# The final 7x7 involution phase put under `tc.manual_schedule()`

A Trainium2 kernel in Tile, reviewed for correctness before it was run.

## The reference

~~~python
import numpy as np
import jax
import jax.numpy as jnp
def _softmax(x, axis=-1):
    return jax.nn.softmax(x, axis=axis)
def _gelu(x):
    return jax.nn.gelu(x, approximate=True)
def _silu(x):
    return jax.nn.silu(x)
def _sigmoid(x):
    return jax.nn.sigmoid(x)
def _layernorm(x, axis=-1, eps=1e-5):
    m = jnp.mean(x, axis=axis, keepdims=True)
    v = jnp.var(x, axis=axis, keepdims=True)
    return (x - m) / jnp.sqrt(v + eps)
def _scatter_add(tgt, idx, src, axis=0):
    return tgt.at[idx].add(src)
def _segment_sum(src, seg, n):
    return jax.ops.segment_sum(src, seg, n)
kernel_name = 'mk_conv_preact_d4_conv_nhwc256_289937'
def setup_inputs(seed: int = 0):
    np.random.seed(seed)
    _w = jnp.asarray
    def _rec_inputs():
        import jax
        import jax.numpy as jnp
        _gk = jax.random.key(seed)
        x = -0.0003929 + 0.9999 * jax.random.normal(jax.random.fold_in(_gk, 1), (16, 64, 64, 256), jnp.float32)
        return x
    x = _rec_inputs()
    def _L0_conv_setup():
        import jax, jax.numpy as jnp
        import numpy as np
        HEADS = 8
        DIM_HEAD = 32
        HIDDEN = HEADS * DIM_HEAD
        DIM = 256
        EPS = 1e-06
        key = jax.random.key(seed)
        k1, k2, k3 = jax.random.split(key, 3)
        b, h, w = (16, 64, 64)
        x = jax.random.normal(k1, (b, h, w, DIM), dtype=jnp.float32)
        Wqkv = jax.random.normal(k2, (DIM, 3 * HIDDEN), dtype=jnp.float32) * (1.0 / np.sqrt(DIM))
        Wout = jax.random.normal(k3, (HIDDEN, DIM), dtype=jnp.float32) * (1.0 / np.sqrt(HIDDEN))
        bout = jnp.zeros((DIM,), dtype=jnp.float32)
        ln_scale = jnp.ones((DIM,), dtype=jnp.float32)
        ln_bias = jnp.zeros((DIM,), dtype=jnp.float32)
        return {'x': x, 'Wqkv': Wqkv, 'Wout': Wout, 'bout': bout, 'ln_scale': ln_scale, 'ln_bias': ln_bias}
    _L0_conv_all = _L0_conv_setup()
    _L0_conv_in = {k: v for k, v in _L0_conv_all.items() if k in ('Wqkv', 'Wout', 'bout', 'ln_scale', 'ln_bias', )}
    del _L0_conv_all
    def _L1_conv_setup():
        import jax, jax.numpy as jnp
        import numpy as np
        from jax import lax
        B_, H_, W_, C_ = (32, 56, 56, 256)
        RED = 16
        STATE = 16
        EPS = 1e-05
        def _s6(m, A, d_w, d_b, B_w, B_b, C_w, C_b):
            delta = jax.nn.softplus(m @ d_w.T + d_b)
            Bm = m @ B_w.T + B_b
            Cm = m @ C_w.T + C_b
            dA = jnp.exp(delta[..., None] * A)
            dBx = (delta * m)[..., None] * Bm[:, :, None, :]
            a_t = jnp.moveaxis(dA, 1, 0)
            b_t = jnp.moveaxis(dBx, 1, 0)
            c_t = jnp.moveaxis(Cm[:, :, None, :], 1, 0)
            def step(h, abc):
                a, b, c = abc
                h = a * h + b
                y = jnp.sum(h * c, axis=-1)
                return (h, y)
            h0 = jnp.zeros_like(a_t[0])
            _, ys = lax.scan(step, h0, (a_t, b_t, c_t))
            return jnp.moveaxis(ys, 0, 1)
        key = jax.random.key(seed)
        ks = jax.random.split(key, 10)
        x = jax.random.normal(ks[0], (B_, H_, W_, C_), jnp.float32)
        ca_w1 = jax.random.normal(ks[1], (C_ // RED, C_), jnp.float32) * 0.05
        ca_w2 = jax.random.normal(ks[2], (C_, C_ // RED), jnp.float32) * 0.05
        lsa_w = jax.random.normal(ks[3], (7, 7, 2, 1), jnp.float32) * 0.05
        A = -jnp.exp(jax.random.normal(ks[4], (1, STATE), jnp.float32) * 0.5)
        d_w = jax.random.normal(ks[5], (1, 1), jnp.float32) * 0.5
        d_b = jnp.zeros((1,), jnp.float32)
        B_w = jax.random.normal(ks[6], (STATE, 1), jnp.float32) * 0.5
        B_b = jnp.zeros((STATE,), jnp.float32)
        C_w = jax.random.normal(ks[7], (STATE, 1), jnp.float32) * 0.5
        C_b = jnp.zeros((STATE,), jnp.float32)
        bn_gamma = jnp.ones((C_,), jnp.float32)
        bn_beta = jnp.zeros((C_,), jnp.float32)
        return dict(x=x, ca_w1=ca_w1, ca_w2=ca_w2, lsa_w=lsa_w, A=A, d_w=d_w, d_b=d_b, B_w=B_w, B_b=B_b, C_w=C_w, C_b=C_b, bn_gamma=bn_gamma, bn_beta=bn_beta)
    _L1_conv_all = _L1_conv_setup()
    _L1_conv_in = {k: v for k, v in _L1_conv_all.items() if k in ('ca_w1', 'ca_w2', 'lsa_w', 'A', 'd_w', 'd_b', 'B_w', 'B_b', 'C_w', 'C_b', 'bn_gamma', 'bn_beta', )}
    del _L1_conv_all
    def _L2_conv_setup():
        import jax, jax.numpy as jnp
        import numpy as np
        F = 256
        K = 3
        G = 16
        RR = 4
        BN_EPS = 0.001
        key = jax.random.key(seed)
        ks = jax.random.split(key, 8)
        C = 256
        Cr = F // RR
        KKG = K * K * G
        s = lambda k, sh, fan: jax.random.normal(k, sh, jnp.float32) * (1.0 / np.sqrt(fan))
        return {'x': jax.random.normal(ks[0], (4, 128, 128, C), jnp.float32), 'Wr': s(ks[1], (C, Cr), C), 'br': jnp.zeros((Cr,), jnp.float32), 'gamma': jnp.ones((Cr,), jnp.float32), 'beta': jnp.zeros((Cr,), jnp.float32), 'mean': jax.random.normal(ks[2], (Cr,), jnp.float32) * 0.1, 'var': jax.random.uniform(ks[3], (Cr,), jnp.float32, 0.5, 1.5), 'Ws': s(ks[4], (Cr, KKG), Cr), 'bs': jnp.zeros((KKG,), jnp.float32), 'Wi': s(ks[5], (C, F), C), 'bi': jnp.zeros((F,), jnp.float32)}
    _L2_conv_all = _L2_conv_setup()
    _L2_conv_in = {k: v for k, v in _L2_conv_all.items() if k in ('Wr', 'br', 'gamma', 'beta', 'mean', 'var', 'Ws', 'bs', 'Wi', 'bi', )}
    del _L2_conv_all
    def _L3_conv_setup():
        import jax, jax.numpy as jnp
        import numpy as np
        K = 7
        G = 16
        BN_EPS = 0.001
        key = jax.random.key(seed)
        ks = jax.random.split(key, 6)
        B, H, W, C = (4, 56, 56, 256)
        Cr = C // 4
        x = jax.random.normal(ks[0], (B, H, W, C), dtype=jnp.float32)
        w_reduce = jax.random.normal(ks[1], (C, Cr), dtype=jnp.float32) * (1.0 / np.sqrt(C))
        gamma = jnp.ones((Cr,), dtype=jnp.float32)
        beta = jnp.zeros((Cr,), dtype=jnp.float32)
        mean = jax.random.normal(ks[2], (Cr,), dtype=jnp.float32) * 0.1
        var = jax.random.uniform(ks[3], (Cr,), dtype=jnp.float32) + 0.5
        w_span = jax.random.normal(ks[4], (Cr, K * K * G), dtype=jnp.float32) * (1.0 / np.sqrt(Cr))
        b_span = jnp.zeros((K * K * G,), dtype=jnp.float32)
        return {'x': x, 'w_reduce': w_reduce, 'gamma': gamma, 'beta': beta, 'mean': mean, 'var': var, 'w_span': w_span, 'b_span': b_span}
    _L3_conv_all = _L3_conv_setup()
    _L3_conv_in = {k: v for k, v in _L3_conv_all.items() if k in ('w_reduce', 'gamma', 'beta', 'mean', 'var', 'w_span', 'b_span', )}
    del _L3_conv_all
    return {
        "x": x,
        "L0_conv_Wqkv": _L0_conv_in["Wqkv"],
        "L0_conv_Wout": _L0_conv_in["Wout"],
        "L0_conv_bout": _L0_conv_in["bout"],
        "L0_conv_ln_scale": _L0_conv_in["ln_scale"],
        "L0_conv_ln_bias": _L0_conv_in["ln_bias"],
        "L1_conv_ca_w1": _L1_conv_in["ca_w1"],
        "L1_conv_ca_w2": _L1_conv_in["ca_w2"],
        "L1_conv_lsa_w": _L1_conv_in["lsa_w"],
        "L1_conv_A": _L1_conv_in["A"],
        "L1_conv_d_w": _L1_conv_in["d_w"],
        "L1_conv_d_b": _L1_conv_in["d_b"],
        "L1_conv_B_w": _L1_conv_in["B_w"],
        "L1_conv_B_b": _L1_conv_in["B_b"],
        "L1_conv_C_w": _L1_conv_in["C_w"],
        "L1_conv_C_b": _L1_conv_in["C_b"],
        "L1_conv_bn_gamma": _L1_conv_in["bn_gamma"],
        "L1_conv_bn_beta": _L1_conv_in["bn_beta"],
        "L2_conv_Wr": _L2_conv_in["Wr"],
        "L2_conv_br": _L2_conv_in["br"],
        "L2_conv_gamma": _L2_conv_in["gamma"],
        "L2_conv_beta": _L2_conv_in["beta"],
        "L2_conv_mean": _L2_conv_in["mean"],
        "L2_conv_var": _L2_conv_in["var"],
        "L2_conv_Ws": _L2_conv_in["Ws"],
        "L2_conv_bs": _L2_conv_in["bs"],
        "L2_conv_Wi": _L2_conv_in["Wi"],
        "L2_conv_bi": _L2_conv_in["bi"],
        "L3_conv_w_reduce": _L3_conv_in["w_reduce"],
        "L3_conv_gamma": _L3_conv_in["gamma"],
        "L3_conv_beta": _L3_conv_in["beta"],
        "L3_conv_mean": _L3_conv_in["mean"],
        "L3_conv_var": _L3_conv_in["var"],
        "L3_conv_w_span": _L3_conv_in["w_span"],
        "L3_conv_b_span": _L3_conv_in["b_span"],
    }
def reference(x, L0_conv_Wqkv, L0_conv_Wout, L0_conv_bout, L0_conv_ln_scale, L0_conv_ln_bias, L1_conv_ca_w1, L1_conv_ca_w2, L1_conv_lsa_w, L1_conv_A, L1_conv_d_w, L1_conv_d_b, L1_conv_B_w, L1_conv_B_b, L1_conv_C_w, L1_conv_C_b, L1_conv_bn_gamma, L1_conv_bn_beta, L2_conv_Wr, L2_conv_br, L2_conv_gamma, L2_conv_beta, L2_conv_mean, L2_conv_var, L2_conv_Ws, L2_conv_bs, L2_conv_Wi, L2_conv_bi, L3_conv_w_reduce, L3_conv_gamma, L3_conv_beta, L3_conv_mean, L3_conv_var, L3_conv_w_span, L3_conv_b_span):
    import jax
    import jax.numpy as jnp
    def _L0_conv_ref(x, Wqkv, Wout, bout, ln_scale, ln_bias):
        import jax, jax.numpy as jnp
        import numpy as np
        HEADS = 8
        DIM_HEAD = 32
        HIDDEN = HEADS * DIM_HEAD
        DIM = 256
        EPS = 1e-06
        b, h, w, c = x.shape
        n = h * w
        qkv = jnp.einsum('bhwc,cf->bhwf', x, Wqkv)
        q, k, v = jnp.split(qkv, 3, axis=-1)
        q = q.reshape(b, -1, n, HEADS)
        k = k.reshape(b, -1, n, HEADS)
        v = v.reshape(b, -1, n, HEADS)
        q = jax.nn.softmax(q, axis=-3)
        k = jax.nn.softmax(k, axis=-2)
        q = q / jnp.sqrt(jnp.float32(DIM_HEAD))
        v = v / jnp.float32(n)
        context = jnp.einsum('bdnh,benh->bdeh', k, v)
        out = jnp.einsum('bdeh,bdnh->benh', context, q)
        out = out.reshape(b, h, w, HIDDEN)
        out = jnp.einsum('bhwc,cf->bhwf', out, Wout) + bout
        mu = jnp.mean(out, axis=-1, keepdims=True)
        var = jnp.mean(jnp.square(out - mu), axis=-1, keepdims=True)
        out = (out - mu) * jax.lax.rsqrt(var + EPS) * ln_scale + ln_bias
        return out
    def _L1_conv_ref(x, ca_w1, ca_w2, lsa_w, A, d_w, d_b, B_w, B_b, C_w, C_b, bn_gamma, bn_beta):
        import jax, jax.numpy as jnp
        import numpy as np
        from jax import lax
        B_, H_, W_, C_ = (32, 56, 56, 256)
        RED = 16
        STATE = 16
        EPS = 1e-05
        def _s6(m, A, d_w, d_b, B_w, B_b, C_w, C_b):
            delta = jax.nn.softplus(m @ d_w.T + d_b)
            Bm = m @ B_w.T + B_b
            Cm = m @ C_w.T + C_b
            dA = jnp.exp(delta[..., None] * A)
            dBx = (delta * m)[..., None] * Bm[:, :, None, :]
            a_t = jnp.moveaxis(dA, 1, 0)
            b_t = jnp.moveaxis(dBx, 1, 0)
            c_t = jnp.moveaxis(Cm[:, :, None, :], 1, 0)
            def step(h, abc):
                a, b, c = abc
                h = a * h + b
                y = jnp.sum(h * c, axis=-1)
                return (h, y)
            h0 = jnp.zeros_like(a_t[0])
            _, ys = lax.scan(step, h0, (a_t, b_t, c_t))
            return jnp.moveaxis(ys, 0, 1)
        Bn, H, W, C = x.shape
        avg = jnp.mean(x, axis=(1, 2))
        mx = jnp.max(x, axis=(1, 2))
        fc = lambda v: jax.nn.relu(v @ ca_w1.T) @ ca_w2.T
        ca_gate = jax.nn.sigmoid(fc(avg) + fc(mx))[:, None, None, :]
        xc = x * ca_gate
        m = jnp.mean(xc, axis=-1, keepdims=True).reshape(Bn, H * W, 1)
        y = _s6(m, A, d_w, d_b, B_w, B_b, C_w, C_b).reshape(Bn, H, W, 1)
        ma = xc * jax.nn.sigmoid(y)
        feat = jnp.concatenate([jnp.mean(xc, axis=-1, keepdims=True), jnp.max(xc, axis=-1, keepdims=True)], axis=-1)
        s = lax.conv_general_dilated(feat, lsa_w, (1, 1), 'SAME', dimension_numbers=('NHWC', 'HWIO', 'NHWC'))
        sa = xc * jax.nn.sigmoid(s)
        x2 = ma + sa
        mean = jnp.mean(x2, axis=(0, 1, 2))
        var = jnp.var(x2, axis=(0, 1, 2))
        out = (x2 - mean) * lax.rsqrt(var + EPS) * bn_gamma + bn_beta
        return jax.nn.relu(out)
    def _L2_conv_ref(x, Wr, br, gamma, beta, mean, var, Ws, bs, Wi, bi):
        import jax, jax.numpy as jnp
        import numpy as np
        F = 256
        K = 3
        G = 16
        RR = 4
        BN_EPS = 0.001
        B, H, W, _ = x.shape
        KK = K * K
        r = jnp.einsum('bhwc,cd->bhwd', x, Wr) + br
        r = jax.nn.relu((r - mean) * jax.lax.rsqrt(var + BN_EPS) * gamma + beta)
        w = jnp.einsum('bhwd,dk->bhwk', r, Ws) + bs
        w = w.reshape(B, H, W, G, KK)[:, :, :, :, None, :]
        xi = jnp.einsum('bhwc,cf->bhwf', x, Wi) + bi
        pad = (K - 1) // 2
        xp = jnp.pad(xi, ((0, 0), (pad, pad), (pad, pad), (0, 0)))
        patches = jnp.stack([xp[:, i:i + H, j:j + W, :] for i in range(K) for j in range(K)], axis=3)
        patches = patches.reshape(B, H, W, G, F // G, KK)
        out = jnp.sum(w * patches, axis=-1)
        return out.reshape(B, H, W, F)
    def _L3_conv_ref(x, w_reduce, gamma, beta, mean, var, w_span, b_span):
        import jax, jax.numpy as jnp
        import numpy as np
        K = 7
        G = 16
        BN_EPS = 0.001
        B, H, W, C = x.shape
        Cg = C // G
        r = jnp.einsum('bhwc,cd->bhwd', x, w_reduce)
        r = jax.nn.relu((r - mean) * (gamma / jnp.sqrt(var + BN_EPS)) + beta)
        kgen = jnp.einsum('bhwd,de->bhwe', r, w_span) + b_span
        kgen = kgen.reshape(B, H, W, G, K * K)
        p = (K - 1) // 2
        xp = jnp.pad(x, ((0, 0), (p, p), (p, p), (0, 0)))
        patches = jnp.stack([xp[:, i:i + H, j:j + W, :] for i in range(K) for j in range(K)], axis=3)
        patches = patches.reshape(B, H, W, K * K, G, Cg)
        out = jnp.einsum('bhwgk,bhwkgc->bhwgc', kgen, patches)
        return out.reshape(B, H, W, C)
    def _gn(v, G=32, eps=1e-5):
        B_, H_, W_, C_ = v.shape
        g = v.reshape(B_, H_, W_, G, C_ // G)
        m = jnp.mean(g, axis=(1, 2, 4), keepdims=True)
        s = jnp.var(g, axis=(1, 2, 4), keepdims=True)
        return ((g - m) / jnp.sqrt(s + eps)).reshape(v.shape)
    def _ln_c(v, eps=1e-6):
        m = jnp.mean(v, axis=-1, keepdims=True)
        s = jnp.var(v, axis=-1, keepdims=True)
        return (v - m) / jnp.sqrt(s + eps)
    def _ln_t(v, eps=1e-5):
        m = jnp.mean(v, axis=-1, keepdims=True)
        s = jnp.var(v, axis=-1, keepdims=True)
        return (v - m) / jnp.sqrt(s + eps)
    def _to_tokens(v):
        B_, H_, W_, C_ = v.shape
        return v.reshape(B_, H_ * W_, C_)
    def _from_tokens(t, like):
        return t.reshape(like.shape)
    x = x + _L0_conv_ref(_gn(x), L0_conv_Wqkv, L0_conv_Wout, L0_conv_bout, L0_conv_ln_scale, L0_conv_ln_bias)
    x = x + _L1_conv_ref(_gn(x), L1_conv_ca_w1, L1_conv_ca_w2, L1_conv_lsa_w, L1_conv_A, L1_conv_d_w, L1_conv_d_b, L1_conv_B_w, L1_conv_B_b, L1_conv_C_w, L1_conv_C_b, L1_conv_bn_gamma, L1_conv_bn_beta)
    x = x + _L2_conv_ref(_gn(x), L2_conv_Wr, L2_conv_br, L2_conv_gamma, L2_conv_beta, L2_conv_mean, L2_conv_var, L2_conv_Ws, L2_conv_bs, L2_conv_Wi, L2_conv_bi)
    x = x + _L3_conv_ref(_gn(x), L3_conv_w_reduce, L3_conv_gamma, L3_conv_beta, L3_conv_mean, L3_conv_var, L3_conv_w_span, L3_conv_b_span)
    return x
~~~

## The kernel before

This version passed the check below.

Parts that the change does not touch are left out, as marked.

~~~python
from contextlib import ExitStack
import numpy as np
import concourse.bass as bass
import concourse.tile as tile
from concourse import mybir
from concourse._compat import with_exitstack
F32 = mybir.dt.float32
AF = mybir.ActivationFunctionType
ALU = mybir.AluOpType
AX = mybir.AxisListType
PSUM = bass.MemoryType.PSUM
P = 128
C = 256
HW = 64
NT = HW * HW
NCH = 8
CT = 512
NB = 32
GN_EPS = 1e-5
LN_EPS = 1e-6
BN1_EPS = 1e-5
BN_EPS = 1e-3
PW = HW + 2
PR = HW // 2 + 2
TR, TC = 3, 8
NTR, NTC = 22, HW // TC
TILE_IN = (TR + 6) * (TC + 6)
TILE_OUT = TR * TC
SPAN = P + (TR - 1) * (TC + 6) + TC - 1
# ... lines 30 to 33 left out
def network(ctx: ExitStack, tc: tile.TileContext, a: dict, out: bass.AP):
    nc = tc.nc
    NI = a["x"].shape[0]
    cp = ctx.enter_context(tc.tile_pool(name="const", bufs=1))
    small = ctx.enter_context(tc.tile_pool(name="small", bufs=3))
    dram = ctx.enter_context(tc.tile_pool(name="dram", bufs=1, space=bass.MemoryType.DRAM))
    def const(name, shape, src=None):
        t = cp.tile(shape, F32, tag=name, name=name)
        if src is not None:
            nc.sync.dma_start(out=t, in_=src)
        return t
    gates = ExitStack()
    gp = gates.enter_context(tc.tile_pool(name="gates", bufs=1))
    def gconst(name, shape):
        return gp.tile(shape, F32, tag=name, name=name)
# ... lines 49 to 59 left out
    gm3 = const("gm3", [P, NI, 2])
    rs3 = const("rs3", [P, NI, 2])
    bnp = gconst("bnp", [P, 2, 2])
    x1_d = dram.tile([NI, 2, P, NT], F32, tag="x1_d", name="x1_d")
    x_d = dram.tile([NI, NCH, P, 2, CT], F32, tag="x_d", name="x_d")
    fac_d = dram.tile([NI * NB, P], F32, tag="fac_d", name="fac_d")
    x2_d = dram.tile([NI, NCH, P, 2, CT], F32, tag="x2_d", name="x2_d")
    x3_d = dram.tile([NI, NT, C], F32, tag="x3_d", name="x3_d")
    c3_d = dram.tile([NI, P, 2, NT], F32, tag="c3_d", name="c3_d")
    strips = dram.tile([NI, 2, HW + 9, TC + 6, NTC, P], F32, tag="strips", name="strips")
    def inv_sqrt(dst, var, eps):
        n = dst.shape[-1]
        v = small.tile([P, n], F32, tag=f"isq{n}", name="isq")
# ... lines 73 to 79 left out
    def group_norm(stats, pool):
        mv = small.tile([P, 2, 2], F32, tag="gn_mv", name="gn_mv")
# ... lines 82 to 84 left out
        pg = pool.tile([P, CT], F32, tag="sm", name="pg")
        nc.tensor.matmul(pg[:, 0:2], lhsT=gmat, rhs=mv[:, :, 0], start=True, stop=True)
        gm = small.tile([P, 2], F32, tag="gn_m", name="gn_m")
        nc.vector.tensor_copy(gm, pg[:, 0:2])
        dev = small.tile([P, 2], F32, tag="gn_d", name="gn_d")
# ... lines 90 to 93 left out
        pv = pool.tile([P, CT], F32, tag="sm", name="pv")
        nc.tensor.matmul(pv[:, 0:2], lhsT=gmat, rhs=dev, start=True, stop=True)
        rstd = small.tile([P, 2], F32, tag="gn_r", name="gn_r")
# ... lines 97 to 111 left out
    with ExitStack() as st:
        pc = st.enter_context(tc.tile_pool(name="a_const", bufs=1))
        def aconst(name, shape, src=None):
            t = pc.tile(shape, F32, tag=name, name=name)
            if src is not None:
                nc.sync.dma_start(out=t, in_=src)
            return t
        wq = aconst("wq", [P, 2, 768], a["wqkv"].rearrange("(h p) f -> p h f", p=P))
        wo = aconst("wo", [P, 2, C], a["wout"].rearrange("(h p) f -> p h f", p=P))
        bout = aconst("bout", [P, C], a["bout"].partition_broadcast(P))
        for v in (wo[:, 0], wo[:, 1], bout):
            mean = small.tile([P, 1], F32, tag="wmean", name="wmean")
# ... lines 124 to 132 left out
        slots = st.enter_context(tc.tile_pool(name="a_slots", bufs=8))
        wk = st.enter_context(tc.tile_pool(name="a_work", bufs=2))
        tr = st.enter_context(tc.tile_pool(name="a_tr", bufs=3, space=PSUM))
        mm = st.enter_context(tc.tile_pool(name="a_mm", bufs=2, space=PSUM))
        sm = st.enter_context(tc.tile_pool(name="a_sm", bufs=1, space=PSUM))
        st0, gn0, qkv, ctx_m, om, st1, mxs = {}, {}, {}, {}, {}, {}, {}
        loaded, stores = {}, []
        def load(kind, i, ch):
            if kind == "xin":
                t = []
                for k in range(2):
                    t.append(wk.tile([P, 2, C], F32, tag="xin", name="xin", bufs=4))
                    t0 = ch * CT + k * 256
                    nc.sync.dma_start(
                        out=t[k], in_=a["x"][i, t0 : t0 + 256, :].rearrange("(d p) c -> p d c", p=P)
                    )
            else:
                tag = "xn" if kind == "xn" else "x1"
                t = wk.tile([P, 2, CT], F32, tag=tag, name=kind, bufs=2 if kind == "xn" else 4)
                src = x_d[i, ch]
                if kind == "xm":
                    src = x1_d[i, :, :, ch * CT : (ch + 1) * CT].rearrange("h p t -> p h t")
                nc.sync.dma_start(out=t, in_=src)
            loaded[kind, i, ch] = t
        def entered(i, ch):
            if ch == 0:
                for h in range(2):
                    for r0, n in ((0, 3), (67, 6)):
                        nc.sync.dma_start(
                            out=strips[i, h, r0 : r0 + n].rearrange("r w t c -> (r w) (t c)"),
                            in_=a["zero"][0 : n * (TC + 6), :],
                        )
                    for tj, c0 in ((0, 0), (NTC - 1, TC + 3)):
                        nc.sync.dma_start(
                            out=strips[i, h, 3:67, c0 : c0 + 3, tj, :],
                            in_=a["zero"][0:HW, 0 : 3 * P].rearrange("r (w c) -> r w c", w=3),
                        )
                st0[i] = wk.tile([P, 2, NCH, 6], F32, tag="st0", name="st0")
            xin = loaded.pop(("xin", i, ch))
            xc = wk.tile([P, 2, CT], F32, tag="x1", name="xc", bufs=4)
            for h in range(2):
                pt = tr.tile([P, CT], F32, tag="tr", name="pt")
# ... lines 175 to 179 left out
                nc.vector.bn_stats(st0[i][:, h, ch, :], pt)
            stores.append((x_d[i, ch], xc))
            if ch == NCH - 1:
                chains.append(norm0(i))
        def norm0(i):
            _, gm, rstd = yield from group_norm(st0.pop(i), sm)
            nb = small.tile([P, 2], F32, tag="gn_b", name="gn_b")
            nc.vector.tensor_tensor(nb, gm, rstd, ALU.mult)
# ... lines 188 to 190 left out
        def normalised0(i, hf, ch):
            xn = loaded.pop(("xn", i, ch))
            normalised(xn, xn, *gn0[i])
            normal[i, hf, ch] = xn
        def attended(i, hf, ch, between):
            if ch == 0:
                qa = slots.tile([P, 32, NB, 4], F32, tag="slot", name="qa")
                ka = slots.tile([P, 32, NB, 4], F32, tag="slot", name="ka")
                va = slots.tile([P, 32, 129], F32, tag="slot", name="va")
                nc.gpsimd.memset(va[:, :, 128:129], 1.0)
                qkv[i, hf] = (qa, ka, va)
            qa, ka, va = qkv[i, hf]
            xn = normal.pop((i, hf, ch))
            for dp in range(2):
                pq = mm.tile([P, 2, CT], F32, tag="mm", name="pq")
# ... lines 206 to 229 left out
        def tree_max(parts, halves):
            t = wk.tile([P, 1024], F32, tag="y", name="mx", bufs=3)
# ... lines 232 to 238 left out
        def context(i, hf):
# ... lines 240 to 247 left out
            pk = sm.tile([P, CT], F32, tag="sm", name="pk")
            nc.tensor.transpose(pk[:, 0:P], t[:, 0:P], ident)
            kmc = small.tile([P, 1], F32, tag="kmc", name="kmc")
            nc.vector.tensor_reduce(kmc, pk[:, 0:P], AX.X, ALU.max)
            diag = wk.tile([P, P], F32, tag="diag", name="diag")
            nc.vector.tensor_scalar(diag, ident, kmc, None, ALU.mult)
            yield
            pb = sm.tile([P, CT], F32, tag="sm", name="pb")
# ... lines 256 to 264 left out
            pctx = sm.tile([P, CT], F32, tag="sm", name="pctx")
# ... lines 266 to 270 left out
            rz = small.tile([P, 1], F32, tag="rz", name="rz")
            nc.vector.reciprocal(rz, pctx[:, 128:129])
            cs = wk.tile([P, 132], F32, tag="cs", name="cs")
            nc.vector.scalar_tensor_tensor(cs[:, 0:P], pctx[:, 0:P], rz, hmask, ALU.mult, ALU.mult)
            nc.vector.tensor_copy(cs[:, P:132], hsum)
            ctx_m[i, hf] = cs
        def weighted(i, hf):
            qa = qkv[i, hf][0]
# ... lines 279 to 290 left out
            parts = [qa[:, jh * 16 : (jh + 1) * 16] for jh in range(2)]
            for jh, part in enumerate(parts):
                nc.gpsimd.tensor_tensor(
                    part,
# ... lines 295 to 302 left out
            om[i, hf] = slots.tile([P, NB, 32, 4], F32, tag="slot", name="o")
        def output(i, hf, jg):
            qa = qkv[i, hf][0]
            pt = tr.tile([P, CT], F32, tag="tr", name="pt")
# ... lines 307 to 310 left out
            qT = wk.tile([P, CT], F32, tag="t", name="qT", bufs=4)
            nc.scalar.copy(qT, pt)
            yield
            cs, o = ctx_m[i, hf], om[i, hf]
            po = mm.tile([P, 2, CT], F32, tag="mm", name="po")
            pov = po[:, :, 0:264].rearrange("p b (j e) -> p b j e", j=2)
            for q in range(4):
                nc.tensor.matmul(
                    pov[:, q // 2, q % 2], lhsT=qT[:, q * P : (q + 1) * P], rhs=cs,
                    start=True, stop=True,
                )
            rq = small.tile([P, 2, 2, 4], F32, tag="rq", name="rq")
# ... lines 323 to 330 left out
        def projected0(i, ch):
            if ch == 0:
                st1[i] = wk.tile([P, 2, NCH, 6], F32, tag="st1", name="st1")
                mxs[i] = wk.tile([P, 2, NCH], F32, tag="mxs", name="mxs")
            x1 = loaded.pop(("x1", i, ch))
            oT = []
            for hf in range(2):
                pt = tr.tile([P, CT], F32, tag="tr", name="pt")
# ... lines 339 to 344 left out
                t = wk.tile([P, CT], F32, tag="t", name="oT", bufs=4)
                nc.scalar.copy(t, pt)
                oT.append(t)
            yield
            py = mm.tile([P, 4, C], F32, tag="mm", name="py")
# ... lines 350 to 355 left out
            y = wk.tile([P, 4, C], F32, tag="y", name="y", bufs=3)
            nc.vector.tensor_tensor(y, py, bout.unsqueeze(1).broadcast_to([P, 4, C]), ALU.add)
            ss = small.tile([P, 4], F32, tag="ss", name="ss")
            sq = wk.tile([P, C], F32, tag="sq", name="sq", bufs=1)
# ... lines 360 to 362 left out
            rsy = small.tile([P, 4], F32, tag="rsy", name="rsy")
# ... lines 364 to 367 left out
            for h in range(2):
                pt = tr.tile([P, CT], F32, tag="tr", name="pt")
# ... lines 370 to 373 left out
                t = wk.tile([P, CT], F32, tag="t", name="yT", bufs=4)
# ... lines 375 to 381 left out
                nc.vector.bn_stats(st1[i][:, h, ch, :], x1[:, h])
            stores.append(
                (x1_d[i, :, :, ch * CT : (ch + 1) * CT].rearrange("h p t -> p h t"), x1)
            )
            if ch == NCH - 1:
                chains.append(gate1(i))
        def gate1(i):
            mv, gm, rstd = yield from group_norm(st1.pop(i), sm)
            av = small.tile([P, 2, 2], F32, tag="av", name="av")
            nc.vector.tensor_copy(av[:, :, 0], mv[:, :, 0])
            nc.vector.tensor_reduce(av[:, :, 1], mxs.pop(i), AX.X, ALU.max)
            for h in range(2):
                nc.vector.tensor_scalar(
# ... lines 395 to 398 left out
            ph = sm.tile([P, CT], F32, tag="sm", name="ph")
# ... lines 400 to 403 left out
            hr = small.tile([16, 2], F32, tag="hr", name="hr")
            nc.vector.tensor_scalar(hr, ph[0:16, 0:2], 0.0, None, ALU.max)
            hs = small.tile([16, 1], F32, tag="hs", name="hs")
            nc.vector.tensor_tensor(hs, hr[:, 0:1], hr[:, 1:2], ALU.add)
            yield
            pg = sm.tile([P, CT], F32, tag="sm", name="pgate")
# ... lines 410 to 413 left out
            gate = small.tile([P, 2], F32, tag="gate", name="gate")
# ... lines 415 to 419 left out
        def mapped(i, ch):
            xc = loaded.pop(("xm", i, ch))
            affine(xc, xc, i)
            px = mm.tile([P, 4, C], F32, tag="mm", name="px")
# ... lines 424 to 431 left out
        def jobs(n):
# ... lines 433 to 437 left out
            if at(i):
                todo.append(("q", i, hf, t))
            if hf == 0:
                if at(i + 1):
                    todo.append(("xin", i + 1, t))
            elif at(i - 1):
                todo.append(("x1", i - 1, t))
            if at(i - 2) and (t >= 2 if hf == 0 else t < 2):
                todo.append(("xm", i - 2, (t - 2) % NCH))
            return todo
        PARTS = ((), (), (0,), (1,), (2,), (3,), (4, 5), (6, 7))
# ... lines 449 to 454 left out
        for ch in range(NCH):
            load("xin", 0, ch)
            entered(0, ch)
            for dst, src in stores:
                nc.sync.dma_start(out=dst, in_=src)
            stores.clear()
        while chains:
# ... lines 462 to 465 left out
        for n in range(2 * NCH * (NI + 1) + NCH + 2):
# ... lines 467 to 469 left out
            for dst, src in done:
                nc.sync.dma_start(out=dst, in_=src)
            loads(n + 1)
            if t == 0 and 0 <= before[0] < NI:
                chains.append(context(*before))
            if t == 1 and 0 <= before[0] < NI:
                chains.append(weighted(*before))
            todo = {job[0]: job[1:] for job in jobs(n)}
            parts = [output(*before, jg) for jg in PARTS[t]] if 0 <= before[0] < NI else []
# ... lines 479 to 510 left out
            step()
            if t == NCH - 1 and 0 <= before[0] < NI:
                del qkv[before], ctx_m[before]
                if m >= 3 and m % 2:
                    for k in range(2):
                        om.pop((m // 2 - 1, k), None)
    with ExitStack() as st:
        pc = st.enter_context(tc.tile_pool(name="s_const", bufs=1))
        wk = st.enter_context(tc.tile_pool(name="s_work", bufs=3))
        tr = st.enter_context(tc.tile_pool(name="s_tr", bufs=2, space=PSUM))
        mm = st.enter_context(tc.tile_pool(name="s_mm", bufs=2, space=PSUM))
        sm = st.enter_context(tc.tile_pool(name="s_sm", bufs=2, space=PSUM))
        def sconst(name, shape, src=None):
            t = pc.tile(shape, F32, tag=name, name=name)
            if src is not None:
                nc.sync.dma_start(out=t, in_=src)
            return t
        bng = sconst("bng", [P, 2], a["bn_gamma"])
# ... lines 529 to 535 left out
        with tc.tile_pool(name="s_conv", bufs=1) as pcv:
            bmask = pcv.tile([P, 7, HW], F32, tag="bmask", name="bmask")
            nc.sync.dma_start(out=bmask, in_=a["bmask"])
            lsa = pcv.tile([P, 7, 7, 2], F32, tag="lsa", name="lsa")
            nc.sync.dma_start(
                out=lsa.rearrange("p i j c -> p (i j c)"), in_=a["lsa_w"].partition_broadcast(P)
            )
            band = pcv.tile([P, 7, 2, HW], F32, tag="band", name="band")
            term = pcv.tile([P, 7, 2, HW], F32, tag="term", name="term")
# ... lines 545 to 566 left out
        psc = sm.tile([P, NI, NB], F32, tag="sm", name="psc")
# ... lines 568 to 590 left out
        ysc = sconst("ysc", [P, NI, NB])
        last = {}
        for ch in range(NCH):
            for b in range(0, NI, 8):
                n = min(8, NI - b)
                pr = tr.tile([P, CT], F32, tag="tr", name="pr")
# ... lines 597 to 601 left out
                rows = wk.tile([40, CT], F32, tag="rows", name="rows")
                nc.scalar.copy(rows[0 : 5 * n], pr[0 : 5 * n, :])
                pa = tr.tile([P, CT], F32, tag="tr", name="pa")
                pbc = mm.tile([P, 2, CT], F32, tag="mm", name="pbc")
                for k, dst in enumerate((pa, pbc[:, 0, :], pbc[:, 1, :])):
                    nc.tensor.matmul(
                        dst, lhsT=w40[0 : 5 * n, k, :], rhs=rows[0 : 5 * n], start=True, stop=True
                    )
                da = wk.tile([P, CT], F32, tag="da", name="da")
                nc.scalar.activation(da, pa, AF.Exp)
                hst = wk.tile([P, CT], F32, tag=f"hst{b}", name="hst", bufs=2)
                nc.vector.tensor_tensor_scan(
                    hst, da, pbc[:, 0, :],
                    0.0 if b not in last else last[b][:, CT - 1 : CT],
                    ALU.mult, ALU.add,
                )
                last[b] = hst
                hc = wk.tile([P, CT], F32, tag="hc", name="hc")
                nc.vector.tensor_tensor(hc, hst, pbc[:, 1, :], ALU.mult)
                pys = tr.tile([P, CT], F32, tag="tr", name="pys")
# ... lines 622 to 633 left out
        for k in range(0, NI * NB, P):
            n = min(P, NI * NB - k)
            pt = tr.tile([P, CT], F32, tag="tr", name="pt")
# ... lines 637 to 639 left out
            fr = wk.tile([P, P], F32, tag="fr", name="fr")
            nc.scalar.copy(fr[0:n], pt[0:n, 0:P])
            nc.sync.dma_start(out=fac_d[k : k + n, :], in_=fr[0:n])
        facr = fac_d.rearrange("(i d) p -> i (d p)", i=NI)
        for i in range(NI):
            st2 = wk.tile([P, 2, NCH, 6], F32, tag="st2", name="st2")
            for ch in range(NCH):
                tk = slice(ch * CT, (ch + 1) * CT)
                x1 = wk.tile([P, 2, CT], F32, tag="x1", name="x1", bufs=4)
                nc.sync.dma_start(out=x1, in_=x1_d[i, :, :, tk].rearrange("h p t -> p h t"))
                pf = wk.tile([P, CT], F32, tag="pf", name="pf", bufs=4)
                nc.sync.dma_start(out=pf, in_=facr[i, tk].partition_broadcast(P))
                for h in range(2):
                    nc.vector.scalar_tensor_tensor(
# ... lines 654 to 683 left out
    def folded(pool, name, mean, var, gamma, beta, shift):
        v = pool.tile([P, 5], F32, tag=f"{name}_v", name="v")
        for n, src in enumerate((mean, var, gamma, beta, shift)):
            if src is None:
                nc.vector.memset(v[:, n : n + 1], 0.0)
            else:
                for k in range(2):
                    nc.sync.dma_start(out=v[k * 64 : k * 64 + 64, n : n + 1], in_=a[src])
        sb = pool.tile([P, 3], F32, tag=f"{name}_sb", name="sb")
        nc.vector.tensor_scalar(v[:, 1:2], v[:, 1:2], BN_EPS, None, ALU.add)
# ... lines 694 to 700 left out
    def scaled(pool, psum, w, rstd, gm, n, tag):
        t = pool.tile([P, 2, n], F32, tag=tag, name=tag)
        for h in range(2):
            nc.vector.tensor_scalar(t[:, h], w[:, h], rstd[:, h : h + 1], None, ALU.mult)
        pm = psum.tile([P, CT], F32, tag="sm", name="pm")
# ... lines 706 to 713 left out
    with ExitStack() as st:
        pc = st.enter_context(tc.tile_pool(name="b_const", bufs=1))
        wk = st.enter_context(tc.tile_pool(name="b_work", bufs=2))
        xs_p = st.enter_context(tc.tile_pool(name="b_xs", bufs=6))
        pd_p = st.enter_context(tc.tile_pool(name="b_pd", bufs=2))
        tr = st.enter_context(tc.tile_pool(name="b_tr", bufs=2, space=PSUM))
        sm = st.enter_context(tc.tile_pool(name="b_sm", bufs=1, space=PSUM))
        pwp = st.enter_context(tc.tile_pool(name="b_pw", bufs=3, space=PSUM))
        acc = st.enter_context(tc.tile_pool(name="b_acc", bufs=2, space=PSUM))
        gmb = {}
        def bconst(name, shape, src=None):
            t = pc.tile(shape, F32, tag=name, name=name)
            if src is not None:
                nc.sync.dma_start(out=t, in_=src)
            return t
        wr2 = bconst("wr2", [P, 2, 64], a["Wr"].rearrange("(h p) f -> p h f", p=P))
        wi = bconst("wi", [P, 2, C], a["Wi"].rearrange("(h p) f -> p h f", p=P))
        bi = bconst("bi", [P, 2], a["bi"])
        ws = bconst("ws", [65, 144])
        nc.sync.dma_start(out=ws[0:64, :], in_=a["Ws"])
        nc.sync.dma_start(out=ws[64:65, :], in_=a["bs"])
        sb2 = folded(pc, "l2", "L2_mean", "L2_var", "L2_gamma", "L2_beta", "br")
        pad = bconst("pad", [P, 2, PR, PW, 2])
# ... lines 737 to 739 left out
        for b in range(2):
            rt = bconst(f"rt{b}", [65, CT])
            nc.vector.memset(rt[64:65, :], 1.0)
            rts.append(rt)
        segments = involution_segments()
        st0, st3, gn2 = {}, {}, {}
        loaded, stores = [], []
        def load(name, shape, *parts, bufs=2):
            t = wk.tile(shape, F32, tag=name, name=name, bufs=bufs)
            for dst, src in parts:
                nc.sync.dma_start(out=dst(t), in_=src)
            loaded.append((name, t))
        def taken(name):
            n = [k for k, _ in loaded].index(name)
            return loaded.pop(n)[1]
        def load_layer1(i, rc):
            tks = [slice(g * 2048 + rc * 256, g * 2048 + rc * 256 + 256) for g in range(2)]
# ... lines 757 to 769 left out
        def end_of_layer1(i, rc):
            if rc == 0:
                st0[i] = wk.tile([P, 2, NCH, 6], F32, tag="st0", name="st0")
            x1, pf = taken("x1"), taken("pf")
            zs = [wk.tile([P, 2, 256], F32, tag="z", name="z", bufs=1), pf]
            for h, z in enumerate(zs):
                nc.vector.scalar_tensor_tensor(
                    z, x1[:, h], gm1[:, i, h : h + 1], pf, ALU.subtract, ALU.mult
                )
            yield
            x2 = wk.tile([P, 2, CT], F32, tag="x2", name="x2")
            for h, z in enumerate(zs):
                nc.scalar.activation(
                    z, z, AF.Relu, bias=bnp[:, 1, h : h + 1], scale=ab[:, 0, i, h : h + 1]
# ... lines 784 to 786 left out
                )
            stores.append((x2_d[i, rc], x2))
            yield
            for h in range(2):
                nc.vector.bn_stats(st0[i][:, h, rc, :], x2[:, h])
            if rc == NCH - 1:
                chains.append(norm2(i))
        def norm2(i):
            _, gm, rstd = yield from group_norm(st0.pop(i), sm)
            wrs = wk.tile([P, 2, 64], F32, tag="wrs", name="wrs")
            w = wk.tile([P, 2, C], F32, tag="wis", name="wis")
# ... lines 798 to 801 left out
            pm = sm.tile([P, CT], F32, tag="sm", name="pm")
# ... lines 803 to 809 left out
            b2 = small.tile([64, 1], F32, tag="b2", name="b2")
            nc.vector.tensor_scalar(b2, pm[0:64, 2:3], sb2[0:64, 2:3], sb2[0:64, 1:2], ALU.mult, ALU.add)
            bis = small.tile([P, 2], F32, tag="bis", name="bis")
            nc.vector.tensor_tensor(bis, bi, pm[:, 0:2], ALU.subtract)
            gn2[i] = (wrs, b2, w, bis)
        def projected(i, rc):
            _, _, w, bis = gn2[i]
            x2 = taken("x2p")
            for fh in range(2):
                px = tr.tile([P, CT], F32, tag="tr", name="px")
# ... lines 820 to 833 left out
        def reduced2(i, rc):
# ... lines 835 to 837 left out
            pr = sm.tile([P, CT], F32, tag="sm", name="pr")
# ... lines 839 to 844 left out
        def weights(rt, oh):
            pw = pwp.tile([P, 4, 72], F32, tag="pw", name="pw")
# ... lines 847 to 852 left out
        def patches(i, rc, between):
            xs = []
            for j in range(3):
                t = xs_p.tile([P, 6, C + 8], F32, tag="xs", name="xs")
                for e in range(0, 6, 2):
                    pt = tr.tile([P, 2, C], F32, tag="tr", name="pt")
# ... lines 859 to 865 left out
                if j:
                    nc.scalar.copy(xs[-1][:, :, C:], t[:, :, 0:8])
                xs.append(t)
                if j == 0:
                    between()
            nc.scalar.copy(xs[2][:, 0:5, C:], xs[0][:, 1:6, 0:8])
            return xs
        ON_PE = 1
        def residual(x2):
            los = []
            for oh in range(2):
                lo = acc.tile([P, 4, P], F32, tag="acc", name="lo")
                los.append(lo)
                n = 0 if oh else ON_PE
                for r in [*range(n, 4), *range(n)]:
# ... lines 881 to 886 left out
        def products(oh, pw, xs):
            pd = pd_p.tile([P, 4, P, 9], F32, tag="pd", name="pd")
# ... lines 889 to 910 left out
        def turned(i, rc, x3):
            c3 = wk.tile([P, 2, 2, 256], F32, tag="c3", name="c3", bufs=2)
            for oh in range(2):
                pt = tr.tile([P, 4, P], F32, tag="tr", name="pt")
# ... lines 915 to 920 left out
            for g in range(2):
                stores.append((x3n[g][:, rc * 4 : rc * 4 + 4], x3[g:P:2]))
            for h in range(2):
                stores.append((
                    c3_d[i, :, h].rearrange("p (g t) -> p g t", g=2)[
                        :, :, rc * 256 : rc * 256 + 256
# ... lines 927 to 930 left out
        def statistics3(i, rc, c3):
            if rc == 0:
                st3[i] = wk.tile([P, 2, NCH, 6], F32, tag="st3", name="st3")
            for oh in range(2):
                nc.vector.bn_stats(st3[i][:, oh, rc, :], c3[:, oh].rearrange("p g t -> p (g t)"))
            if rc == NCH - 1:
                chains.append(norm3(i))
        def norm3(i):
            _, gm, rstd = yield from group_norm(st3.pop(i), sm)
            nc.vector.tensor_copy(gm3[:, i, :], gm)
            nc.vector.tensor_copy(rs3[:, i, :], rstd)
            gmb[i] = wk.tile([P, C], F32, tag="gmb", name="gmb", bufs=1)
            dg = wk.tile([P, 2, P], F32, tag="dg", name="dg", bufs=1)
# ... lines 944 to 946 left out
            pb = sm.tile([P, CT], F32, tag="sm", name="pb")
# ... lines 948 to 951 left out
        def centred(i, rc):
# ... lines 953 to 956 left out
            for g in range(2):
                r0 = 3 + 32 * g + 4 * rc
                for tj in range(NTC):
                    lo, hi = max(0, tj * TC - 3), min(HW, tj * TC + TC + 3)
                    c0 = lo - tj * TC + 3
                    for h in range(2):
                        stores.append((
                            strips[i, h, r0 : r0 + 4, c0 : c0 + hi - lo, tj, :].rearrange(
                                "r w c -> w r c"
# ... lines 966 to 968 left out
        LAG = (0, 9, 17, 27)
        TURNS = NI * NCH + LAG[3]
# ... lines 971 to 984 left out
        for n in range(TURNS):
# ... lines 986 to 989 left out
            for dst, src in done:
                nc.sync.dma_start(out=dst, in_=src)
            nxt_cen = jobs(n + 1)[3]
            if nxt_cen:
# ... lines 994 to 1000 left out
            if inv:
                w1 = weights(now[1], 1)
                x3 = wk.tile([P, 4, C], F32, tag="x3", name="x3", bufs=3)
            step()
            def prepare():
                x2r, rt = reduced2(*nxt)
                ahead = [x2r, rt]
                ahead.append(patches(*nxt, lambda: ahead.append(weights(rt, 0))))
                return ahead
            if nxt and nxt[1]:
                ahead = prepare()
            step()
# ... lines 1013 to 1025 left out
            step()
            if nxt and not nxt[1]:
                ahead = prepare()
            if inv:
# ... lines 1030 to 1040 left out
        for dst, src in stores:
            nc.sync.dma_start(out=dst, in_=src)
    gates.close()
    with ExitStack() as st:
        pc = st.enter_context(tc.tile_pool(name="c_const", bufs=1))
        wk = st.enter_context(tc.tile_pool(name="c_work", bufs=2))
        wm_p = st.enter_context(tc.tile_pool(name="c_wm", bufs=4))
        sm = st.enter_context(tc.tile_pool(name="c_sm", bufs=2, space=PSUM))
        wg = st.enter_context(tc.tile_pool(name="c_wg", bufs=3, space=PSUM))
        def cconst(name, shape, src=None):
            t = pc.tile(shape, F32, tag=name, name=name)
            if src is not None:
                nc.sync.dma_start(out=t, in_=src)
            return t
        wr3 = cconst("wr3", [P, 2, 64], a["w_reduce"].rearrange("(h p) f -> p h f", p=P))
# ... lines 1056 to 1059 left out
        spanb = cconst("spanb", [P, 16 * TILE_OUT], a["spanb"])
        gpar = cconst("gpar", [P, 2], a["gpar"])
        sb3 = folded(pc, "l3", "L3_mean", "L3_var", "L3_gamma", "L3_beta", None)
        rt = cconst("rt3", [P, TR, TC, NTR, NTC])
        nc.gpsimd.memset(rt, 0.0)
        red = {}
        def load_reduced(tp, i):
            nr = min(2 * TR, HW - tp * TR)
            c3 = wk.tile([P, 2, 2 * TR * HW], F32, tag="c3", name="c3")
            nc.sync.dma_start(
                out=c3[:, :, 0 : nr * HW], in_=c3_d[i, :, :, tp * TR * HW : (tp * TR + nr) * HW]
            )
            return c3
        def reduced(i, tp, c3):
            if tp == 0:
                w, pm = scaled(
                    wk, sm, wr3t.rearrange("p h k f -> p h (k f)"), rs3[:, i], gm3[:, i], P, "wr"
                )
                b3 = small.tile([P, 1], F32, tag="b3", name="b3")
                nc.vector.tensor_scalar(b3, pm[:, 0:1], sb3[:, 2:3], sb3[:, 1:2], ALU.mult, ALU.add)
                red[i] = (w, b3)
            w, b3 = red[i]
            nr = min(2 * TR, HW - tp * TR)
            pr = sm.tile([P, 2 * TR, TC, NTC], F32, tag="sm", name="pr")
            prf = pr.rearrange("k r a b -> k (r a b)")
# ... lines 1085 to 1090 left out
            for oi in range(TR):
                rows = range(oi, nr, TR)
                nc.scalar.activation(
                    rt[:, oi, :, tp : tp + len(rows), :],
                    src[:, oi : rows[-1] + 1 : TR].rearrange("k r t c -> k c r t"),
                    AF.Relu, bias=b3, scale=sb3[:, 0:1],
                )
        rto = rt.rearrange("k a b t u -> k (a b) (t u)")
        NTL = NTR * NTC
        def matrices(h):
            wm = []
            for q in range(4):
                w = wm_p.tile([P, NTL, 2 * TILE_OUT], F32, tag="wm", name="wm")
                wm.append(w)
                for n in range(12):
                    pk = wg.tile([P, 2, CT], F32, tag="wg", name="pk")
# ... lines 1107 to 1126 left out
                    else:
# ... lines 1128 to 1133 left out
                        )
            return wm
        def rows_of(td):
            nl = min(3, (HW - td * TR) // 2)
            return nl, slice(td * TR * HW, td * TR * HW + nl * P)
        def load_patches(i, h, td):
            xws = []
            for ti in range(td, td + 2):
                xw = wk.tile([P, NTC, P], F32, tag="xw", name="xw", bufs=6)
                nc.sync.dma_start(
                    out=xw.rearrange("p t c -> p (t c)"),
                    in_=strips[i, h].rearrange("r w t c -> (r w) (t c)")[
                        ti * TR * (TC + 6) : ti * TR * (TC + 6) + P
                    ],
                )
                xws.append(xw)
            return xws
        def load_residual(i, h, td):
            nl, tk = rows_of(td)
            ot = wk.tile([P, 3, P], F32, tag="ot", name="ot", bufs=3)
            nc.sync.dma_start(
                out=ot[:, 0:nl, :],
                in_=x3_d[i, tk, h * P : (h + 1) * P].rearrange("(l p) c -> p l c", p=P),
            )
            return ot
        def involution7(h, td, wm, msk, xws):
            ex = wk.tile([P, 2, TR * HW], F32, tag="ex", name="ex")
            pa = wg.tile([P, 2, CT], F32, tag="wg", name="pa")
            for k in range(2):
                pav = pa[:, k, 0 : 2 * TR * HW].rearrange("c (g a w) -> c (g a) w", g=2, w=HW)
                for tj in range(NTC):
                    for q in range(4):
                        nc.tensor.matmul(
                            pav[32 * q : 32 * q + 32, :, tj * TC : (tj + 1) * TC],
                            lhsT=xws[k][0:TILE_IN, tj, 32 * q : 32 * q + 32],
                            rhs=wm[q][0:TILE_IN, (td + k) * NTC + tj, :].rearrange(
                                "p (g w) -> p g w", w=TC
                            ),
                            start=True, stop=True,
                        )
                pag = pa[:, k, 0 : 2 * TR * HW].rearrange("c (g t) -> c g t", g=2)
                nc.scalar.activation(ex[:, k], pag[:, 0], AF.Identity, scale=msk[:, h, 0:1])
                nc.vector.scalar_tensor_tensor(
                    ex[:, k], pag[:, 1], msk[:, h, 1:2], ex[:, k], ALU.mult, ALU.add
                )
            return ex
        def finished(i, h, td, ex, ot):
            nl, tk = rows_of(td)
            po = sm.tile([P, 3, P], F32, tag="sm", name="po")
            exf = ex.rearrange("c k t -> c (k t)")
            for l in range(nl):
                nc.tensor.transpose(po[:, l, :], exf[:, l * P : (l + 1) * P], ident)
            nc.vector.tensor_tensor(ot[:, 0:nl, :], po[:, 0:nl, :], ot[:, 0:nl, :], ALU.add)
            return (
                out[i].rearrange("r w c -> (r w) c")[tk, h * P : (h + 1) * P].rearrange(
                    "(l p) c -> p l c", p=P
                ),
                ot[:, 0:nl, :],
            )
        turns = [(i, h, td) for i in range(NI) for h in range(2) for td in range(0, NTR, 2)]
        for tp in range(0, NTR, 2):
            reduced(0, tp, load_reduced(tp, 0))
        pats = [load_patches(*t) for t in turns[:2]]
        res = [load_residual(*turns[0])]
        cs, last, store = {}, None, None
        for n, (i, h, td) in enumerate(turns):
            if h == 0 and td == 0:
                msk = small.tile([P, 2, 2], F32, tag="msk", name="msk")
                for k in range(2):
                    nc.vector.tensor_scalar(msk[:, k, :], gpar, rs3[:, i, k : k + 1], None, ALU.mult)
            if n + 2 < len(turns):
                pats.append(load_patches(*turns[n + 2]))
            if n + 1 < len(turns):
                res.append(load_residual(*turns[n + 1]))
                i1, h1, td1 = turns[n + 1]
                if h1 == 1 and i1 + 1 < NI:
                    cs[i1 + 1, td1] = load_reduced(td1, i1 + 1)
            if store:
                nc.sync.dma_start(out=store[0], in_=store[1])
            if td == 0:
                wm = matrices(h)
            ex = involution7(h, td, wm, msk, pats.pop(0))
            if last:
                store = finished(*last)
            if h == 1 and i + 1 < NI:
                reduced(i + 1, td, cs.pop((i + 1, td)))
            last = (i, h, td, ex, res.pop(0))
        if store:
            nc.sync.dma_start(out=store[0], in_=store[1])
        store = finished(*last)
        nc.sync.dma_start(out=store[0], in_=store[1])
def scan_rows(v):
    t = np.zeros((8, 5, 3, 8, 16), np.float32)
    for i in range(8):
        for row, n, name in (
            (0, 0, "A"), (1, 1, "B_w"), (2, 1, "B_b"), (3, 2, "C_w"), (4, 2, "C_b")
        ):
            t[i, row, n, i] = v[f"L1_conv_{name}"].reshape(16)
    return t.reshape(40, 3 * P)
def span_rows(w):
    w = w.reshape(-1, 16, 7, 7)
    t = np.zeros((w.shape[0], 16, SPAN), np.float32)
    for r in range(7):
        c = SPAN - P + r * (TC + 6)
        t[:, :, c : c + 7] = w[:, :, r]
    return t
def span_bias(b):
    rows = span_rows(b)[0]
    shifts = [oi * (TC + 6) + oj for oi in range(TR) for oj in range(TC)]
    t = np.stack([rows[:, SPAN - P - s : SPAN - s] for s in shifts], 1)
    return t.transpose(2, 0, 1).reshape(P, 16 * TILE_OUT)
def layouts(v):
# ... lines 1246 to 1250 left out
    return {
# ... lines 1252 to 1284 left out
        "zero": np.zeros((6 * (TC + 6), NTC * P), np.float32),
        "gpar": ((ch[:, None] // 16) % 2 == np.arange(2)[None, :]).astype(np.float32),
        "ident": np.eye(P, dtype=np.float32),
        "gmat": (ch[:, None] // 8 == ch[None, :] // 8).astype(np.float32) / 8,
# ... lines 1289 to 1291 left out
def kernel(**inputs):
# ... lines 1293 to 1296 left out
    for name, v in layouts({k: np.asarray(v) for k, v in inputs.items()}).items():
        v = np.ascontiguousarray(v)
        arrays[f"in_{name}"] = v
        aps[name] = nc.dram_tensor(f"in_{name}", v.shape, F32, kind="ExternalInput").ap()
    n = inputs["x"].shape[0]
    out = nc.dram_tensor("out_0", (n, HW, HW, C), F32, kind="ExternalOutput").ap()
    with tile.TileContext(nc) as tc:
        network(tc, aps, out)
    r = run_bass_kernel_spmd(nc, [arrays], core_ids=[0])
    return r.results[0]["out_0"]
~~~

## The change

The last phase already issues its loads one or two turns ahead, delays each store, and builds the next image's reduced activations during the current image's second half. The change wraps the prologue, the turn loop and the final stores in `tc.manual_schedule()`. The engines then follow this hand-pipelined order instead of one the scheduler derives. The arithmetic, tiles and pools are unchanged.

~~~diff
--- before.py
+++ after.py
@@ -1190,39 +1190,40 @@
                 ),
                 ot[:, 0:nl, :],
             )
         turns = [(i, h, td) for i in range(NI) for h in range(2) for td in range(0, NTR, 2)]
-        for tp in range(0, NTR, 2):
-            reduced(0, tp, load_reduced(tp, 0))
-        pats = [load_patches(*t) for t in turns[:2]]
-        res = [load_residual(*turns[0])]
-        cs, last, store = {}, None, None
-        for n, (i, h, td) in enumerate(turns):
-            if h == 0 and td == 0:
-                msk = small.tile([P, 2, 2], F32, tag="msk", name="msk")
-                for k in range(2):
-                    nc.vector.tensor_scalar(msk[:, k, :], gpar, rs3[:, i, k : k + 1], None, ALU.mult)
-            if n + 2 < len(turns):
-                pats.append(load_patches(*turns[n + 2]))
-            if n + 1 < len(turns):
-                res.append(load_residual(*turns[n + 1]))
-                i1, h1, td1 = turns[n + 1]
-                if h1 == 1 and i1 + 1 < NI:
-                    cs[i1 + 1, td1] = load_reduced(td1, i1 + 1)
+        with tc.manual_schedule():
+            for tp in range(0, NTR, 2):
+                reduced(0, tp, load_reduced(tp, 0))
+            pats = [load_patches(*t) for t in turns[:2]]
+            res = [load_residual(*turns[0])]
+            cs, last, store = {}, None, None
+            for n, (i, h, td) in enumerate(turns):
+                if h == 0 and td == 0:
+                    msk = small.tile([P, 2, 2], F32, tag="msk", name="msk")
+                    for k in range(2):
+                        nc.vector.tensor_scalar(msk[:, k, :], gpar, rs3[:, i, k : k + 1], None, ALU.mult)
+                if n + 2 < len(turns):
+                    pats.append(load_patches(*turns[n + 2]))
+                if n + 1 < len(turns):
+                    res.append(load_residual(*turns[n + 1]))
+                    i1, h1, td1 = turns[n + 1]
+                    if h1 == 1 and i1 + 1 < NI:
+                        cs[i1 + 1, td1] = load_reduced(td1, i1 + 1)
+                if store:
+                    nc.sync.dma_start(out=store[0], in_=store[1])
+                if td == 0:
+                    wm = matrices(h)
+                ex = involution7(h, td, wm, msk, pats.pop(0))
+                if last:
+                    store = finished(*last)
+                if h == 1 and i + 1 < NI:
+                    reduced(i + 1, td, cs.pop((i + 1, td)))
+                last = (i, h, td, ex, res.pop(0))
             if store:
                 nc.sync.dma_start(out=store[0], in_=store[1])
-            if td == 0:
-                wm = matrices(h)
-            ex = involution7(h, td, wm, msk, pats.pop(0))
-            if last:
-                store = finished(*last)
-            if h == 1 and i + 1 < NI:
-                reduced(i + 1, td, cs.pop((i + 1, td)))
-            last = (i, h, td, ex, res.pop(0))
-        if store:
+            store = finished(*last)
             nc.sync.dma_start(out=store[0], in_=store[1])
-        store = finished(*last)
-        nc.sync.dma_start(out=store[0], in_=store[1])
 def scan_rows(v):
     t = np.zeros((8, 5, 3, 8, 16), np.float32)
     for i in range(8):
         for row, n, name in (
~~~

## The check

The check is the build for the chip, then a run in the instruction-level simulator with its race detector on. The run must end, and the outputs must be finite and agree with the reference within bounds. The ways it can end:

A. it passes
B. a data race: two accesses to the same memory (SBUF, PSUM or DRAM) that nothing orders, a PSUM bank conflict among them
C. a semaphore race: a wait that different increments can meet, or an increment or clear that is not ordered with a wait and can change what the wait sees
D. deadlock or hang: instructions wait on each other for ever, whether the build finds the cycle, the simulator stops, or the run times out
E. NaN or inf turns up in an output or on the way
F. wrong values: finite, but they differ from the reference by more than the check allows
G. a read of memory that was never written or still holds another tile's data, or an access out of bounds
H. the build refuses the kernel: no space, an operand or instruction that the hardware rules do not allow, or a check of the builder such as low-precision accumulation
I. the chip stops the program with an error

## The review, before the run

The exact rule of `tc.manual_schedule()` is not shown here. The reading used here is that instructions inside it stay in the order of the code, at least per engine. The arithmetic is unchanged, so the question is whether every rotating buffer can be served in written order. Until now the scheduler could pass over a load that had no slot and run a later store first.

**Residual and output tile `ot` (`bufs=3`): least trusted.** `load_residual` writes it by DMA. `finished` adds the transposed result in place. `nc.sync.dma_start(out=store[0], in_=store[1])` is its last reader, and its slot is free only after that.
- Before the loop: `res = [load_residual(*turns[0])]` writes ot0.
- n=0: ot1 is loaded. Nothing is finished.
- n=1: ot2 is loaded, so all three slots are taken. `finished(*last)` works on ot0 and sets `store`, but the store is not issued.
- n=2: `res.append(load_residual(*turns[n + 1]))` writes ot3. The store of ot0 comes after it, under `if store:`.

At that load, ot0 awaits its store, ot1 awaits `finished` later in turn 2, and ot2 belongs to turn 2 itself. Four tiles are needed and there are three slots. The load of ot3 waits for the release of ot0, and that release needs a store written later.

Both are `nc.sync.dma_start`, so even an order kept only per engine closes the cycle. The Trainium skill ("DMA: Bandwidth & Descriptors") says a DMA's semaphore wait is held on the issuing sequencer before dispatch. A blocked load therefore keeps the store behind it from issuing. Free ordering hid this, because the store of ot0 was ready and could go first. One image gives 22 turns, so n=2 is always reached. Issuing the store before `load_residual`, or giving `ot` four buffers, would remove the cycle.

**Other rotating tiles, in written order:**
- `xw`, `bufs=6`: four tiles before the loop, two more at n=0, six live. Turn n's loads for n+2 reuse the pair read by turn n-1's matmuls, which are already issued. Safe.
- `c3`, `bufs=2`: turn n loads the piece for n+1 while the piece for n awaits `reduced` in the same turn. Two live. The prologue loads and consumes one at a time. Safe.
- `ex`, `bufs=2`: turn n writes ex(n), then `finished` reads ex(n-1). Turn n+1 writes after that read. Safe.
- `wm`, `bufs=4`: `matrices(h)` comes after every `involution7` of the previous half. Safe.
- `rt`: image i+1 overwrites it in turns with `h == 1`, after `matrices(1)` read it at `td == 0`. The next `matrices(0)` comes after all eleven pieces. Safe.
- `msk` and `b3` (three buffers), `wr` (two): one per image, and each is last read before its slot is needed. Safe.

**PSUM.** `wg` has three two-bank tiles and `sm` two one-bank tiles: eight banks, unchanged. `pa` is evacuated inside `involution7`. `pm`, `pr` and `po` are each consumed before a third `sm` tile is written. The visible matmuls use `start=True, stop=True`, with no group left open across turns.

**DRAM.** `strips`, `x3_d` and `c3_d` are produced before this block and only read in it. Manual order should not remove tracked dependencies, so no new race is expected.

**Shapes and numerics.** The last `td` is 20 and gives `nl=2`. The load, add and store all use `0:nl`, so no unwritten part of `ot` is read. The tail still issues the pending store and then the last turn's, as before.

The main way to be wrong is that the context only sets priorities and still lets a ready store pass a blocked load. In that case it passes.

Chances: A 15%, B 2%, C 1%, D 73%, E 1%, F 2%, G 2%, H 3%, I 1%.

Forecast: D.

## The result

The version deadlocked.

~~~text
DeadlockException: Deadlock detected!
Tile ot_54951 (needed by I-54952, InstDMACopy from kernel.py::1154) is waiting for a slot of tag 'ot' (without tag= or offset=, a tile's tag is its name) of pool 'c_work' (bufs=3); all of that tag's slots are held by ot_54433, ot_54442, ot_54870.
If the tiles on a line above must be live at the same time, raise bufs= for their tag or give some of them another tag.
  line 1304, in kernel: with tile.TileContext(nc) as tc:
~~~

## The repair

A later version passed the same check. Against the failing version:

~~~diff
--- before.py
+++ after.py
@@ -1198,25 +1198,25 @@
             res = [load_residual(*turns[0])]
             cs, last, store = {}, None, None
             for n, (i, h, td) in enumerate(turns):
                 if h == 0 and td == 0:
                     msk = small.tile([P, 2, 2], F32, tag="msk", name="msk")
                     for k in range(2):
                         nc.vector.tensor_scalar(msk[:, k, :], gpar, rs3[:, i, k : k + 1], None, ALU.mult)
                 if n + 2 < len(turns):
                     pats.append(load_patches(*turns[n + 2]))
+                if store:
+                    nc.sync.dma_start(out=store[0], in_=store[1])
                 if n + 1 < len(turns):
                     res.append(load_residual(*turns[n + 1]))
                     i1, h1, td1 = turns[n + 1]
                     if h1 == 1 and i1 + 1 < NI:
                         cs[i1 + 1, td1] = load_reduced(td1, i1 + 1)
-                if store:
-                    nc.sync.dma_start(out=store[0], in_=store[1])
                 if td == 0:
                     wm = matrices(h)
                 ex = involution7(h, td, wm, msk, pats.pop(0))
                 if last:
                     store = finished(*last)
                 if h == 1 and i + 1 < NI:
                     reduced(i + 1, td, cs.pop((i + 1, td)))
                 last = (i, h, td, ex, res.pop(0))
             if store:
~~~

## Which parts matter

Each of these was run through the same check:

- only the part of the repair at lines 1207 to 1207 (from `if n + 1 < len(turns):`) of the failing version: deadlocked, as before
- only the part of the repair at lines 1212 to 1213 (from `if store:`) of the failing version: produced NaN or inf ("output 0 (16, 64, 64, 256): relative error nan (under 2e-2 is asked for); farthest at (0, 0, 0, 0): nan for -3.8560166358947754; 16695296 of 16777216 elements are not finite")

## Why

**The fault.** The change puts the turn loop under `tc.manual_schedule()` and keeps the order of its lines. In that order, `res.append(load_residual(*turns[n + 1]))` comes before `if store:` and `nc.sync.dma_start(out=store[0], in_=store[1])`. The load takes a new slot of tag `ot` (`bufs=3`). The store is the last reader of an older `ot` tile.

**Counting the slots:**
- Before the loop, turn 0's residual is loaded: one slot.
- n=0: turn 1's is loaded: two slots. `last` is `None`, so nothing is finished.
- n=1: turn 2's is loaded: three slots. `store` is still `None`. Then `finished(*last)` adds into turn 0's tile and sets `store`.
- n=2: turn 3's is requested. Turn 0's tile awaits its store, turn 1's awaits `finished` later in this trip, and turn 2's is the current turn's. Four tiles are wanted and there are three slots.

**In code order.** At n=2 the waiter, the load of turn 3's tile, stands first. The store of turn 0's tile, which would free a slot, stands after it. The add into turn 0's tile was already written in n=1. So the load waits for a slot, and the store waits behind the load.

**The message fits this trip.** `kernel.py::1154` is the `nc.sync.dma_start` in `load_residual`. If tiles and instructions share one count:
- From `ot_54433` to `ot_54442` is nine: its own DMA, `msk` and two vector operations, then two `xw` tiles with their DMAs, then the next `ot`. That is the pre-loop load followed by n=0.
- From `ot_54870` to `ot_54951` is 81. It covers one residual DMA and 70 numbers for `involution7` (two tiles, 64 matmuls, four evacuations). Then come five for `finished` (`po`, three transposes, one add), two `xw` tiles with DMAs, and the next `ot`. That is n=1 followed by n=2.

So `ot_54951` is the tile requested at n=2.

**Why it passed before.** The earlier version had the same lines and the same `bufs=3` without the context. There the scheduler could reorder ready work, so the ready store could go ahead of the blocked load.

**The repair.** It moves the store above `load_residual`. At each load, the tile of turn n-2 has then had its last read, and turns n-1, n and n+1 fill the three slots. The whole repair passed, outputs included, so it cures the fault.

The move has two halves, and each was run alone:
- With the insertion at 1207 only, the tile is stored twice. The second store, after the load, is still an access that its release must wait for. It deadlocked, as before.
- With the deletion at 1212 to 1213 only, the run got past the build, because the tile is now free after `finished`. But only the two stores after the loop remain. They write the last image's `h == 1` turns at `td` 18 (`nl` 3) and `td` 20 (`nl` 2): 5 × 128 × 128 = 81920 elements. The tool reports 16777216 − 16695296 = 81920 finite elements. The rest of the output was never written and reads as NaN.

Both halves are therefore needed. No line of the repair is idle.

**Not settled.** The exact rule of `tc.manual_schedule()` is not shown. Both DMAs are issued by `nc.sync`, so an order kept per engine is enough, and a stricter one would block too. Raising `bufs` of `ot` to four, as the message suggests, was not run, and neither was whether it fits in SBUF.

## On a chip

The build stops with this message, so no program reaches the chip. If the order were emitted as written, the harm would be a hang: the Trainium skill's "DMA: Bandwidth & Descriptors" page says a DMA's semaphore wait is held on the issuing sequencer, so the waiting load would keep the store behind it on `nc.sync` from issuing. That is inferred from the page and the code; it was not run on a chip.

## The review in hindsight

The forecast was right, and so was the cause. The deciding step was the trip-by-trip count of `ot`, ending in "Four tiles are needed and there are three slots" at n=2, together with the remark that the freeing store is written after the load. The tool's tile numbers count out to that same trip.

The review marked its reading of `tc.manual_schedule()` as an assumption. It then noted that both transfers are `nc.sync.dma_start`, so that "even an order kept only per engine closes the cycle". That made the conclusion independent of whether the order is kept per engine or across engines. It still rested on the order being kept at all, which the review named as the main way to be wrong.

The first remedy it named, issuing the store before `load_residual`, is the repair that passed. Its alternative, "giving `ot` four buffers", was not run. The other rotating buffers it cleared caused no failure in the repaired version.

## What to carry to other kernels

When a loop is moved from free scheduling to written order, recount every rotating tag at the moment of each new first write. A tile counts as live until its last access as written, a delayed store included. That a buffer count worked under free scheduling does not show that it works in written order, because a ready store may have been passing a blocked load. When a releasing store is moved earlier, check that it still follows the tile's last write, and move it rather than copy it: the copy left behind here kept the deadlock, and the deletion alone left most of the output unwritten.
